# A change to a kernel

A Trainium2 kernel in raw Bass. Each change is traced through the code before it is run; then its result is given, and at the end why.

## The inputs

From the reference program:

~~~python
kernel_name = 'mk_gps_d2_gnn_r8_344d21'
~~~

The reference program's inputs, by name, type and shape:

~~~text
x: float32 [1250, 1024]
src: int32 [21250]
dst: int32 [21250]
L0_gnn_rms_w: float32 [1024]
L0_gnn_W_down: float32 [1024, 256]
L0_gnn_Wl: float32 [256, 256]
L0_gnn_Wr: float32 [256, 256]
L0_gnn_att: float32 [4, 64]
L0_gnn_W_up: float32 [256, 1024]
L0_mix_Wq: float32 [1024, 1024]
L0_mix_bq: float32 [1024]
L0_mix_Wk: float32 [1024, 1024]
L0_mix_bk: float32 [1024]
L0_mix_Wv: float32 [1024, 1024]
L0_mix_bv: float32 [1024]
L0_mix_Wo: float32 [1024, 1024]
L0_mix_bo: float32 [1024]
L0_ffn_gate_w: float32 [1024, 8]
L0_ffn_w1: float32 [8, 1024, 512]
L0_ffn_w2: float32 [8, 512, 1024]
L1_gnn_W_self0: float32 [1024, 1024]
L1_gnn_W_neigh0: float32 [1024, 1024]
L1_gnn_b0: float32 [1024]
L1_gnn_W_self1: float32 [1024, 1024]
L1_gnn_W_neigh1: float32 [1024, 1024]
L1_gnn_b1: float32 [1024]
L1_mix_w_qkv: float32 [1024, 3072]
L1_mix_w_o: float32 [1024, 1024]
L1_ffn_Wg: float32 [1024, 8]
L1_ffn_W1: float32 [8, 1024, 256]
L1_ffn_W2: float32 [8, 256, 1024]
~~~

## The kernel

This version passes the check below. Parts that the changes do not touch are left out, as marked.

~~~python
import math
import concourse.bass as bass
from concourse import mybir
from contextlib import ExitStack
F32 = mybir.dt.float32
F32R = mybir.dt.float32r
BF16 = mybir.dt.bfloat16
F16 = mybir.dt.float16
I32 = mybir.dt.int32
U32 = mybir.dt.uint32
ALU = mybir.AluOpType
ACT = mybir.ActivationFunctionType
AX = mybir.AxisListType
N = 1250
D = 1024
P = 128
R = 125
T = N // R
KD = D // P
CHUNKS = [(0, 418), (418, 416), (834, 416)]
SLAB = 256
NSLAB = D // SLAB
BANK = 512
# ... lines 24 to 26 left out
    def __init__(self, eng, sem, base=0):
        self.eng, self.sem, self.base, self.count = eng, sem, base, 0
# ... lines 29 to 32 left out
class Phase:
# ... lines 34 to 42 left out
    def sb(self, name, shape, dt):
        return self.ctx.enter_context(self.nc.sbuf_tensor(f"{self.name}_{name}", shape, dt))
    def ps(self, name, shape, dt=F32):
        return self.ctx.enter_context(self.nc.psum_tensor(f"{self.name}_{name}", shape, dt))
    def sem(self, name):
        self.held.append(self.nc.alloc_semaphore(f"{self.name}_{name}"))
        return self.held[-1]
# ... lines 50 to 74 left out
def norm_phase(nc, name, src, act_hi, act_lo, ident, dst=None, rms=None, normalize=True, load=None, fill=None):
    with Phase(nc, name) as ph:
# ... lines 77 to 88 left out
        s_out = ph.sems("out", 2)
        s_link, s_sq, s_rms, s_rdev = ph.sem("link"), ph.sem("sq"), ph.sem("rms"), ph.sem("rdev")
        rows = src.rearrange("(t p) c -> t p c", p=R)
        out_rows = dst.rearrange("(t p) c -> t p c", p=R) if dst is not None else None
        with nc.Block() as block:
            @block.sync
            def _(sp):
# ... lines 96 to 104 left out
                for t in range(T):
                    if dst is not None:
                        sp.wait_ge(s_y, t + 1)
                        sp.dma_start(out_rows[t], y[:, t % 2, :]).then_inc(s_out[t % 2], 16)
                if dst is not None:
                    for h in range(2):
                        sp.wait_ge(s_out[h], 16 * (T // 2) + 16)
            @block.vector
            def _(dve):
                dve.sem_inc(s_lo, 1)
                with dve.Fori(0, T // 2) as i:
                    link = Link(dve, s_link, 2 * 6 * i)
                    if normalize:
                        for h in range(2):
# ... lines 119 to 132 left out
                            if dst is not None:
                                dve.wait_ge(s_out[h], 16 * i + 16)
# ... lines 135 to 138 left out
                    for h in range(2):
                        dve.wait_ge(s_hi, 2 * i + h + 1)
                        for b in range(2):
                            cols = slice(4 * b, 4 * b + 4)
# ... lines 143 to 182 left out
            def _(pe):
                def pair(i):
                    for h in range(2):
# ... lines 186 to 190 left out
                        for k in range(KD):
                            cols = slice(k * P, (k + 1) * P)
# ... lines 193 to 202 left out
HID = 256
# ... lines 204 to 211 left out
COUNT_BATCHES = 6 * RING
DEEP = 4
# ... lines 214 to 218 left out
def mm3(pe, out, lhs, rhs, first, last):
    pe.matmul(out, lhs[0], rhs[0], start=first, stop=False)
    pe.matmul(out, lhs[0], rhs[1], start=False, stop=False)
    return pe.matmul(out, lhs[1], rhs[0], start=False, stop=last)
# ... lines 223 to 238 left out
def gat_project_phase(nc, act_hi, act_lo, rms, weights, xl, xr, loops, fill):
    with Phase(nc, "proj") as ph:
# ... lines 241 to 248 left out
        bank = [ph.ps(f"bank{b}", [P, BANK]) for b in range(4)]
        s_gain = ph.sem("scaled")
        s_whi, s_wlo = ph.sem("whi"), ph.sem("wlo")
        s_mm, s_hi, s_lo = ph.sem("mm"), ph.sem("hi"), ph.sem("lo")
        s_xm, s_xo, s_st = ph.sem("xm"), ph.sem("xo"), ph.sems("st", 2)
        units = [(m, c) for m in range(KH) for c in range(len(CHUNKS))]
        with nc.Block() as block:
            @block.sync
            def _(sp):
                for t in range(T):
                    sp.wait_ge(s_xo, t + 1)
                    for j, x in enumerate((xl, xr)):
                        sp.dma_start(x[t * R:(t + 1) * R, :], out[:, t % 2, j * HID:(j + 1) * HID]) \
                            .then_inc(s_st[t % 2], 16)
                for h in range(2):
                    sp.wait_ge(s_st[h], 32 * T // 2)
# ... lines 265 to 268 left out
            def _(dve):
# ... lines 270 to 273 left out
                dve.tensor_tensor(wd_lo[:, :, :], wd[:, :, :], wd_hi[:, :, :].bitcast(F32), ALU.subtract) \
                   .then_inc(s_wlo, 1)
                dve.wait_ge(s_whi, 2)
                dve.tensor_tensor(wlr_lo[:, :, :], wlr[:, :, :], wlr_hi[:, :, :].bitcast(F32), ALU.subtract) \
                   .then_inc(s_wlo, 1)
# ... lines 279 to 285 left out
                for t in range(T):
                    dve.wait_ge(s_xm, t + 1)
                    if t >= 2:
                        dve.wait_ge(s_st[t % 2], 32 * (t // 2))
# ... lines 290 to 297 left out
            def _(act):
# ... lines 299 to 302 left out
                for u, (m, c) in enumerate(units):
                    o, n = CHUNKS[c]
                    act.wait_ge(s_mm, u + 1)
                    act.activation(d_hi[:, m, o:o + n], bank[u % 4][:, 0:n], ACT.Copy).then_inc(s_hi, 1)
            @block.tensor
            def _(pe):
                pe.wait_ge(s_wlo, 1)
                for u, (m, c) in enumerate(units):
# ... lines 311 to 317 left out
                    ins.then_inc(s_mm, 1)
                pe.wait_ge(s_wlo, 2)
# ... lines 320 to 330 left out
        self.src, self.dst, self.att, self.xl, self.xr = src, dst, att, xl, xr
# ... lines 332 to 362 left out
    def turns(self, dve, first, g=None):
# ... lines 364 to 369 left out
        def batch(b, u, last=False):
# ... lines 371 to 404 left out
        self.edges, self.dve, self.first, self.g = edges, dve, first, g
# ... lines 406 to 425 left out
def count_phase(nc, src, dst, ident, at, deg_inv, edges):
    with Phase(nc, "count") as ph:
        rows_i = ph.sb("rows_i", [PAIRS, 2, 2 * R], I32)
        rows = ph.sb("rows", [PAIRS, 2, 2 * R], F32)
# ... lines 430 to 434 left out
        first = ph.sb("first", [T, 2], F32)
# ... lines 436 to 439 left out
        before = ph.sb("before", [T, T], F32)
# ... lines 441 to 446 left out
        nil = ph.sb("nil", [R, N], BF16)
# ... lines 448 to 453 left out
        s_rows, s_f, s_tr, s_ends = ph.sem("rows"), ph.sem("f"), ph.sem("tr"), ph.sem("ends")
        s_iota, s_link, s_lim, s_pl = ph.sem("iota"), ph.sem("link"), ph.sem("lim"), ph.sem("pl")
        s_num, s_base, s_span = ph.sem("num"), ph.sem("base"), ph.sem("span")
        s_nil, s_const = ph.sem("nil"), ph.sem("const")
        s_hot, s_used, s_a, s_cp = ph.sem("hot"), ph.sem("used"), ph.sem("a"), ph.sem("cp")
        s_at, s_sb, s_st = ph.sem("at"), ph.sem("sb"), ph.sem("st")
# ... lines 460 to 463 left out
        with nc.Block() as block:
            @block.sync
            def _(sp):
# ... lines 467 to 469 left out
                for t in range(T):
                    sp.wait_ge(s_sb, t + 1)
                    sp.dma_start(at.rearrange("b p d -> p b d")[:, :, t * R:(t + 1) * R], a_tr[:, :, :]) \
                        .then_inc(s_st, 16)
                sp.wait_ge(s_st, 16 * T)
            @block.gpsimd
            def _(pool):
# ... lines 477 to 481 left out
                pool.memset(nil[:, :], 0.0).then_inc(s_nil, 1)
# ... lines 483 to 487 left out
            def _(dve):
# ... lines 489 to 524 left out
                todo = edges.turns(dve, 0)
# ... lines 526 to 547 left out
            def _(act):
                for t in range(T):
# ... lines 550 to 554 left out
                    if t:
                        act.wait_ge(s_st, 16 * t)
# ... lines 557 to 562 left out
            def _(pe):
# ... lines 564 to 579 left out
                pe.wait_ge(s_nil, 1)
# ... lines 581 to 604 left out
def gat_phase(nc, scores, at, xl, ident, w_up, bias, part, dst):
    with Phase(nc, "gat") as ph:
# ... lines 607 to 613 left out
        res = ph.sb("res", [R, 2, HID], F32)
# ... lines 615 to 618 left out
        rows_sb = ph.sb("rows", [R, DEEP, D], F32)
# ... lines 620 to 622 left out
        s_x, s_one = ph.sem("x"), ph.sem("one")
        s_sc, s_cnt, s_loop, s_top = ph.sems("sc", DEEP), ph.sems("cnt", DEEP), ph.sem("loop"), ph.sem("top")
        s_p, s_pt, s_w, s_o = ph.sem("p"), ph.sem("pt"), ph.sem("w"), ph.sem("o")
        s_res, s_rt, s_hi, s_lo, s_link = ph.sem("res"), ph.sem("rt"), ph.sem("hi"), ph.sem("lo"), ph.sem("link")
        s_raw, s_uhi, s_ulo, s_bias = ph.sem("raw"), ph.sem("uhi"), ph.sem("ulo"), ph.sem("bias")
        s_rows, s_biased, s_up, s_add, s_st = ph.sems("rows", DEEP), ph.sem("biased"), ph.sem("up"), ph.sem("add"), ph.sems("st", DEEP)
# ... lines 629 to 639 left out
        with nc.Block() as block:
            @block.sync
            def _(sp):
# ... lines 643 to 648 left out
                def rows(t):
                    if t >= DEEP:
                        sp.wait_ge(s_st[t % DEEP], 16 * (t // DEEP))
                    sp.dma_start(rows_sb[:, t % DEEP, :], part[t * R:(t + 1) * R, :]).then_inc(s_rows[t % DEEP], 16)
                def store(t):
                    sp.wait_ge(s_add, 2 * t + 2)
                    sp.dma_start(dst[t * R:(t + 1) * R, :], rows_sb[:, t % DEEP, :]).then_inc(s_st[t % DEEP], 16)
# ... lines 656 to 673 left out
                for s in range(DEEP):
                    sp.wait_ge(s_st[s], 16 * ((T - 1 - s) // DEEP + 1))
            @block.gpsimd
            def _(pool):
                pool.memset(vals[:, :, :, HD:XW], 1.0).then_inc(s_one, 1)
# ... lines 679 to 683 left out
            def _(dve):
# ... lines 685 to 720 left out
                def add(t, h, c):
                    dve.wait_ge(s_biased, t + 1)
                    dve.wait_ge(s_up, 2 * t + c + 1)
                    cols = slice(c * BANK, (c + 1) * BANK)
                    dve.tensor_tensor(rows_sb[:, h, cols], pr[0:R, :], rows_sb[:, h, cols], ALU.add).then_inc(s_add, 1)
# ... lines 726 to 782 left out
            def _(pe):
# ... lines 784 to 806 left out
                def product(t, c):
                    pe.wait_ge(s_lo, t + 1)
                    if c:
                        pe.wait_ge(s_add, 2 * t + 1)
                    for k in range(KH):
                        ins = mm3(pe, pr[0:R, :], [x[:, k, :] for x in gat], [x[:, k, c * BANK:(c + 1) * BANK] for x in up],
                                  k == 0, k == KH - 1)
                    ins.then_inc(s_up, 1)
# ... lines 815 to 834 left out
                pe.wait_ge(s_one, 1)
# ... lines 836 to 839 left out
PAIR = 2 * HD
SLABS = D // PAIR
MHEADS = D // HD
NC = len(CHUNKS)
QW = CHUNKS[0][1]
WCHUNKS = 6
EDGE_STEPS = {23: (1, 4, 7, 10, 14, 17), 17: (1, 4, 7, 10, 14, 16)}
def mix_phase(nc, name, act_hi, act_lo, wq, wk, wv, biases, sum_eps, flip, ident, mixt, z, edges=None):
# ... lines 848 to 855 left out
    with Phase(nc, name) as ph:
# ... lines 857 to 867 left out
        one = ph.sb("one", [R, PAIR], F32)
        nil = ph.sb("nil", [P, QW], BF16)
# ... lines 870 to 873 left out
        bank = [ph.ps(f"bank{b}", [P, BANK]) for b in range(4)]
# ... lines 875 to 879 left out
        s_y, s_val, s_lo, s_wlo, s_sum, s_slo = (ph.sem(x) for x in ("y", "val", "lo", "wlo", "sum", "slo"))
        s_neg = ph.sem("neg")
        s_st, s_nil, s_one, s_zero = ph.sems("st", NC), ph.sem("nil"), ph.sem("one"), ph.sem("zero")
# ... lines 883 to 913 left out
        with nc.Block() as block:
            @block.sync
            def _(sp):
                def load(g):
                    cols = slice(g * PAIR, (g + 1) * PAIR)
                    for j, m in enumerate((wk, wv, wq)):
                        if flip:
                            if g:
                                sp.wait_ge(s_w, w_at(g - 1, 2 * j + 2))
                            sp.dma_start(raw[:, j * D:(j + 1) * D], m[cols, :]).then_inc(s_raw[j], 16)
                            continue
                        if g and j != 1:
                            sp.wait_ge(s_wlo, w_at(g - 1, 4 if j == 0 else 6))
                        to = raw[:, 2 * D:].rearrange("p (k n) -> p k n", n=PAIR) if j == 2 else \
                            raw[:, 0:2 * D].rearrange("p (k n) -> p k n", n=2 * PAIR)[:, :, j * PAIR:(j + 1) * PAIR]
                        sp.dma_start(to, m[:, cols].rearrange("(k p) n -> p k n", p=P)).then_inc(s_raw[j], 16)
# ... lines 930 to 935 left out
                for j in range(NC):
                    sp.sem_inc(s_st[j], 16)
# ... lines 938 to 943 left out
                for g in range(SLABS):
# ... lines 945 to 948 left out
                    for j, (o, n) in enumerate(CHUNKS):
                        sp.wait_ge(s_num, num_at(g, j + 1))
                        sp.dma_start(mixt[g * P:(g + 1) * P, o:o + n], num[:, j, 0:n]).then_inc(s_st[j], 16)
                for j in range(NC):
                    sp.wait_ge(s_st[j], 16 * SLABS + 16)
            @block.gpsimd
            def _(pool):
                pool.memset(nil[:, :], 0.0).then_inc(s_nil, 1)
                pool.memset(one[:, :], 1.0).then_inc(s_one, 1)
# ... lines 958 to 961 left out
            def _(dve):
# ... lines 963 to 1019 left out
                def weights(count, c, b):
                    dve.wait_ge(s_whi, count)
                    hi, lo = w_part(c)
                    dve.tensor_tensor(lo, w_raw(c, b), hi.bitcast(F32), ALU.subtract).then_inc(s_wlo, 1)
                def slab(g, seq):
                    if has_y:
                        dve.wait_ge(s_val, val_at(g, 0))
                        dve.tensor_scalar(bias_now[:, 0:1], bias_q[:, bass.ds(g, 1)], -1.0, None, ALU.mult)
                        dve.tensor_scalar(bias_now[:, 1:2], bias_q[:, bass.ds(g, 1)], 1.0, None, ALU.add) \
                           .then_inc(s_bnow, 1)
                        dve.wait_ge(s_bias, 32 * g + 32)
                    todo = edges.turns(dve, COUNT_BATCHES, g) if edges is not None else None
                    for i in range(len(seq) + 2):
                        if i < len(seq):
                            start(g, *seq[i])
                        first = i >= 2 and seq[i - 2][0] == "pair"
                        if first:
                            finish(g, *seq[i - 2])
                        if 1 <= i <= len(seq):
                            middle(g, *seq[i - 1])
                        if i >= 2 and not first:
                            finish(g, *seq[i - 2])
                        if todo is not None and i in EDGE_STEPS[len(seq)]:
                            todo.step()
# ... lines 1044 to 1046 left out
                dve.wait_ge(s_one, 1)
                dve.tensor_copy(kv[0][:, :, 2 * PAIR:], one[:, :].unsqueeze(1).to_broadcast([R, T, PAIR]))
                dve.tensor_scalar(kv[1][:, :, 2 * PAIR:], one[:, :].unsqueeze(1).to_broadcast([R, T, PAIR]), 0.0, None,
# ... lines 1050 to 1057 left out
                with dve.Fori(0, SLABS - 1) as g:
                    slab(g, steps)
                at = banks(last_steps)
                slab(SLABS - 1, last_steps)
                dve.wait_ge(s_den, 1)
                for j in range(NC):
                    dve.wait_ge(s_st[j], 16 * SLABS + 16)
                for j, (o, n) in enumerate(CHUNKS):
# ... lines 1066 to 1072 left out
            def _(act):
                def start(g, kind, j):
                    if kind in ("kv", "q"):
                        u, (p, n) = unit(kind, j), width(kind, j)
                        from_, more = bank[at[kind, j][0]][0:p, 0:n], {}
                        if kind == "q":
                            act.wait_ge(s_q, NC * g + j + 1)
# ... lines 1080 to 1094 left out
                    elif kind == "w":
                        if not flip:
                            if j < 4:
                                act.wait_ge(s_kv, T * g + T)
                            else:
                                act.wait_ge(s_q, NC * g + NC)
# ... lines 1101 to 1103 left out
                    elif kind == "n":
                        n = CHUNKS[j][1]
                        act.wait_ge(s_n, NC * g + j + 1)
                        act.wait_ge(s_st[j], 16 * g + 16)
                        act.activation(num[:, j, 0:n], bank[at[kind, j][0]][:, 0:n], ACT.Copy).then_inc(s_num, 1)
                def finish(g, kind, j):
                    if kind in ("kv", "q"):
# ... lines 1111 to 1115 left out
                        elif has_y:
                            act.activation(kv[0][:, j, 0:n], y[0:R, u % 3, 0:n], ACT.Copy).then_inc(s_hi, 1)
                        else:
                            act.activation(kv[0][:, j, 0:PAIR], y[0:R, u % 3, 0:PAIR], ACT.Copy)
                            act.activation(kv[0][:, j, PAIR:n], bank[at[kind, j][0]][0:R, PAIR:n], ACT.Copy) \
                               .then_inc(s_hi, 1)
                    elif kind == "pair":
                        act.wait_ge(s_sum, g + 1)
                        act.activation(sums[0][:, :], sums_f[:, :], ACT.Copy).then_inc(s_shi, 1)
                def weights(count, c, b):
                    if flip:
                        act.wait_ge(s_w, count)
                    act.activation(w_part(c)[0], w_raw(c, b), ACT.Copy).then_inc(s_whi, 1)
                def slab(g, seq):
                    for i in range(len(seq) + 1):
                        late = i < len(seq) and seq[i][0] == "n"
                        if i < len(seq) and not late:
                            start(g, *seq[i])
                        if i >= 1:
                            finish(g, *seq[i - 1])
                        if late:
                            start(g, *seq[i])
                act.sem_inc(s_num, NC)
# ... lines 1139 to 1144 left out
                with act.Fori(0, SLABS - 1) as g:
                    slab(g, steps)
                at = banks(last_steps)
                slab(SLABS - 1, last_steps)
# ... lines 1149 to 1151 left out
            def _(pe):
                def free(g, before):
                    if before is None:
# ... lines 1155 to 1158 left out
                    elif kind == "kv":
                        pe.wait_ge(s_lo, lo_at(g, unit(kind, j) + 1))
                    elif kind == "q":
                        pe.wait_ge(s_val, val_at(g, unit(kind, j) + 1))
                    elif kind == "w":
                        pe.wait_ge(s_wlo, w_at(g + 1, j + 1))
                    else:
                        pe.wait_ge(s_num, num_at(g, j + 1))
                def transpose(c, b):
                    for i in range(4):
                        k = 4 * (c % 2) + i
                        ins = pe.transpose(bank[b][:, i * P:(i + 1) * P],
                                           raw[:, (c // 2) * D + k * P:(c // 2) * D + (k + 1) * P], ident[:, :])
                    ins.then_inc(s_w, 1)
                def slab(g, seq, at):
                    pe.wait_ge(s_wlo, w_at(g, WCHUNKS))
                    pe.wait_ge(s_num, num_at(g, 0))
                    for kind, j in seq:
                        if (kind, j) in at:
                            b, before = at[kind, j]
                            out = bank[b]
                            free(g, before)
                        if kind == "kv":
                            rows = slice(j * R, (j + 1) * R)
                            for k in range(KD):
                                ins = mm3(pe, out[0:R, 0:2 * PAIR], (act_hi[:, k, rows], act_lo[:, k, rows]),
                                          [x[:, k, :] for x in w_kv], k == 0, k == KD - 1)
                            ins.then_inc(s_kv, 1)
                        elif kind == "q":
                            o, n = CHUNKS[j]
                            for k in range(KD):
                                ins = mm3(pe, out[:, 0:n], [x[:, k, :] for x in w_q],
                                          (act_hi[:, k, o:o + n], act_lo[:, k, o:o + n]), k == 0, k == KD - 1)
                            ins.then_inc(s_q, 1)
                        elif kind == "w" and flip:
                            if j % 2 == 0:
                                pe.wait_ge(s_raw[j // 2], 16 * g + 32)
                            transpose(j, b)
                        elif kind == "pair":
                            pe.wait_ge(s_lo, lo_at(g, unit("kv", T - 1) + 1))
                            for t in range(T):
                                ins = mm3(pe, pkv[:, 0:2 * PAIR], [x[:, t, 0:PAIR] for x in kv],
                                          [x[:, t, PAIR:] for x in kv], t == 0, t == T - 1)
                            ins.then_inc(s_pair, 1)
                        elif kind == "n":
                            o, n = CHUNKS[j]
                            if j == 0:
                                pe.wait_ge(s_slo, g + 2)
                                pe.wait_ge(s_lo, lo_at(g, NU))
                            mm3(pe, out[:, 0:n], [x[:, 0:PAIR] for x in sums], [x[:, o:o + n] for x in q], True, True) \
                                .then_inc(s_n, 1)
                            for a, b_ in ((0, 0), (0, 1), (1, 0)):
                                pe.matmul(den[:, j, 0:n], sums[a][:, PAIR:], q[b_][:, o:o + n], start=False, stop=False)
                if flip:
                    for c in range(WCHUNKS):
                        if c % 2 == 0:
                            pe.wait_ge(s_raw[c // 2], 16)
                        if c >= 4:
                            pe.wait_ge(s_wlo, c - 3)
                        transpose(c, c % 4)
                pe.wait_ge(s_nil, 1)
                for j, (o, n) in enumerate(CHUNKS):
                    pe.matmul(den[:, j, 0:n], nil[:, 0:MHEADS], nil[:, 0:n], start=True, stop=False)
                with pe.Fori(0, SLABS - 1) as g:
                    slab(g, steps, banks(steps))
                slab(SLABS - 1, last_steps, banks(last_steps))
                for j, (o, n) in enumerate(CHUNKS):
                    ins = pe.matmul(den[:, j, 0:n], nil[:, 0:MHEADS], nil[:, 0:n], start=False, stop=True)
                ins.then_inc(s_den, 1)
def output_phase(nc, name, act_hi, act_lo, mixt, z, wo, flip, ident, resid, dst, edges=None):
    WC = 4
    DEEP = 4
    with Phase(nc, name) as ph:
        part = ph.sb("part", [P, DEEP, N], F32)
        head_f = ph.sb("head_f", [MHEADS, D], F32)
        head = ph.sb("head", [MHEADS, D], F32R)
# ... lines 1235 to 1244 stand in the diff
            if flip:
                i, half = c // 2, c % 2
                return wide[c % NC][:, :].rearrange("p (k n) -> p k n", n=P), \
# ... lines 1248 to 1253 stand in the diff
                def slab(g):
                    cols = slice(g * SLAB, (g + 1) * SLAB)
                    if g:
                        if flip:
                            sp.wait_ge(s_w, WC * g)
                        else:
                            sp.wait_ge(s_wlo, WC * g)
                    if flip:
                        sp.dma_start(raw[:, :].rearrange("p (i k) -> p i k", i=2),
                                     wo[cols, :].rearrange("(i p) k -> p i k", p=P)).then_inc(s_raw, 16)
                    else:
                        sp.dma_start(raw[:, :].rearrange("p (k n) -> p k n", n=SLAB),
                                     wo[:, cols].rearrange("(k p) n -> p k n", p=P)).then_inc(s_raw, 16)
# ... lines 1267 to 1273 stand in the diff
                    if k >= DEEP:
                        sp.wait_ge(s_plo, k - DEEP + 1)
# ... lines 1276 to 1296 stand in the diff
                                   base=0, pattern=[[1, D]], channel_multiplier=-HD).then_inc(s_one, 1)
                pool.wait_ge(s_one, 2)
                pool.affine_select(out=head_f[:, :], in_=head_f[:, :], compare_op=ALU.is_ge, fill=0.0,
                                   base=HD - 1, pattern=[[-1, D]], channel_multiplier=HD).then_inc(s_one, 1)
                if edges is not None:
                    edges.gpsimd(pool, MIX_END, BATCHES)
            @block.vector
            def _(dve):
                def split(g, c):
                    dve.wait_ge(s_whi, WC * g + c + 1)
                    whole, (hi, lo) = chunk(c, g % 2)
                    dve.tensor_tensor(lo, whole, hi.bitcast(F32), ALU.subtract).then_inc(s_wlo, 1)
                dve.wait_ge(s_one, 3)
                dve.tensor_copy(head[:, :], head_f[:, :]).then_inc(s_head, 1)
                for c in range(WC):
# ... lines 1312 to 1318 stand in the diff
                        dve.wait_ge(s_zb, k + 1)
                        for j, (o, n) in enumerate(CHUNKS):
                            ins = dve.tensor_tensor(part[:, k % DEEP, o:o + n], part[:, k % DEEP, o:o + n], wide[j][:, 0:n],
                                                    ALU.mult)
                        ins.then_inc(s_scaled, 1)
                    if k:
# ... lines 1325 to 1339 stand in the diff
                while todo is not None and todo.left():
                    todo.step()
            @block.scalar
            def _(act):
                def split(g, c):
                    if flip:
                        act.wait_ge(s_w, WC * g + c + 1)
                    else:
                        act.wait_ge(s_raw, 16 * (g + 1))
                        if g >= 2:
                            act.wait_ge(s_mm, T * (g - 1))
                    whole, (hi, lo) = chunk(c, g % 2)
                    act.activation(hi, whole, ACT.Copy).then_inc(s_whi, 1)
                for c in range(WC):
                    split(0, c)
                for k in range(KD):
                    act.wait_ge(s_scaled, k + 1)
                    act.activation(act_hi[:, k, :], part[:, k % DEEP, :], ACT.Copy).then_inc(s_phi, 1)
                for g in range(1, NSLAB):
                    for c in range(WC):
                        split(g, c)
            @block.tensor
            def _(pe):
                def transpose(g, c):
                    pe.wait_ge(s_raw, 16 * (g + 1))
                    n = WC * g + c
                    if c >= NC:
                        pe.wait_ge(s_wlo, n - NC + 1)
                    elif g:
                        pe.wait_ge(s_wlo, WC * g)
                    i, half = c // 2, c % 2
                    for k in range(4):
                        at = i * D + (4 * half + k) * P
                        ins = pe.transpose(wide[c % NC][:, k * P:(k + 1) * P], raw[:, at:at + P], ident[:, :])
                    ins.then_inc(s_w, 1)
                if flip:
# ... lines 1376 to 1383 stand in the diff
                        for s in range(2):
# ... lines 1385 to 1403 stand in the diff
LIST = 3
PARTS = 5
CAPR = CAP0 // LIST
H0 = 512
KH0 = H0 // P
CAP1 = N // E_N
H1 = 256
KH1 = H1 // P
BLOCKS = N // P + E_N
def exact_exp(dve, link, x, whole, rest, poly):
    every = (slice(None),) * 3
    n, bits = whole[:, 0, :, :], whole[:, 1, :, :]
    link(dve.tensor_scalar(x[every], x[every], -87.0, None, ALU.max))
    link(dve.tensor_scalar(n, x[every], 1.0 / math.log(2.0), None, ALU.mult))
    link(dve.tensor_copy(poly[every], n))
    ln2 = 0.693359375
    dve.tensor_scalar(bits, poly[every], 127.0, None, ALU.add)
    link(dve.scalar_tensor_tensor(rest[every], poly[every], -ln2, x[every], ALU.mult, ALU.add))
    link(dve.scalar_tensor_tensor(rest[every], poly[every], ln2 - math.log(2.0), rest[every], ALU.mult, ALU.add))
    dve.tensor_scalar(bits, bits, 23, None, ALU.logical_shift_left)
    link(dve.tensor_scalar(poly[every], rest[every], 1.0 / math.factorial(10), None, ALU.mult))
    for k in range(9, 0, -1):
        link(dve.scalar_tensor_tensor(poly[every], poly[every], 1.0 / math.factorial(k), rest[every], ALU.add, ALU.mult))
    link(dve.scalar_tensor_tensor(x[every], poly[every], 1.0, bits.bitcast(F32), ALU.add, ALU.mult))
def gate_steps(ph, nc, ident):
    gate = ph.sb("gate", [P, KD, E_N], F32)
    g_hi, g_lo = (ph.sb(f"gate_{s}", [P, KD, E_N], F32R) for s in ("hi", "lo"))
    prob = ph.sb("prob", [R, T, E_N], F32)
    top = ph.sb("gtop", [R, T], F32)
    score = ph.sb("score_t", [E_N, N], F32)
    wide_ps = ph.ps("wide", [E_N, NC, BANK])
    ps = ph.ps("gates", [R, T, E_N])
    whole = ph.sb("whole", [R, 2, T, E_N], I32)
    rest = ph.sb("rest", [R, T, E_N], F32)
    poly = ph.sb("poly", [R, T, E_N], F32)
    s_g, s_ghi, s_glo, s_mm = ph.sem("g_in"), ph.sem("g_hi"), ph.sem("g_lo"), ph.sem("g_mm")
# ... lines 1440 to 1442 left out
    def scalar(act):
        act.wait_ge(s_g, 16)
        act.activation(g_hi[:, :, :], gate[:, :, :], ACT.Copy).then_inc(s_ghi, 1)
        for j, (o, n) in enumerate(CHUNKS):
            act.wait_ge(s_mm, j + 1)
            act.activation(score[:, o:o + n], wide_ps[:, j, 0:n], ACT.Copy).then_inc(s_score, 1)
    def tensor(pe, act_hi, act_lo):
        pe.wait_ge(s_glo, 1)
        for j, (o, n) in enumerate(CHUNKS):
            for k in range(KD):
                ins = mm3(pe, wide_ps[:, j, 0:n], (g_hi[:, k, :], g_lo[:, k, :]),
                          (act_hi[:, k, o:o + n], act_lo[:, k, o:o + n]), k == 0, k == KD - 1)
            ins.then_inc(s_mm, 1)
        pe.wait_ge(s_score, NC)
        for t in range(T):
            ins = pe.transpose(ps[:, t, :], score[:, t * R:(t + 1) * R], ident[0:E_N, 0:E_N])
        ins.then_inc(s_turned, 1)
    def vector(dve):
# ... lines 1461 to 1465 left out
        link(dve.tensor_reduce(top[:, :], ps[:, :, :], AX.X, ALU.max))
        link(dve.tensor_tensor(prob[:, :, :], ps[:, :, :], wide, ALU.subtract))
# ... lines 1468 to 1490 left out
        ins = pe.matmul(out[:, :, :], under[:, :], mask[:, :, :], start=True, stop=False)
# ... lines 1492 to 1498 left out
def pick_steps(ph, nc, prob, s_prob, most):
# ... lines 1500 to 1509 left out
    pcnt = ph.ps("pcnt", [R, T, E_N])
    prank = ph.ps("prank", [R, T, E_N])
# ... lines 1512 to 1558 left out
        ins = pe.transpose(pt[:, t // 4, (t % 4) * R:(t % 4 + 1) * R], x[:, t, :], ident[0:R, 0:R])
# ... lines 1560 to 1563 left out
        ins = dve.tensor_copy(out[:, 4 * b * R:4 * b * R + n], pt[:, b, 0:n])
    return ins
def choose_phase(nc, act_hi, act_lo, gate_w, ident, chosen, share):
    with Phase(nc, "choose") as ph:
        prob, s_prob, _, g_sync, g_scalar, g_tensor, g_vector = gate_steps(ph, nc, ident)
        picked, before, p_pool, p_tensor, p_vector = pick_steps(ph, nc, prob, s_prob, CAP0)
# ... lines 1570 to 1579 left out
        pb = ph.ps("pb", [R, T, E_N])
        pc = ph.ps("pc", [CAPR, LIST, E_N, PARTS])
        s_iota, s_mask, s_place, s_at = ph.sem("iota"), ph.sem("mask"), ph.sem("place"), ph.sem("at")
        nil = ph.sb("nil", [R, LIST * E_N * PARTS], BF16)
        s_nil, s_list = ph.sem("nil"), ph.sem("list")
        s_hot, s_used, s_got, s_link = ph.sem("hot"), ph.sem("used"), ph.sem("got"), ph.sem("link")
        with nc.Block() as block:
# ... lines 1587 to 1590 left out
            def _(pool):
                p_pool(pool)
                pool.memset(nil[:, :], 0.0).then_inc(s_nil, 1)
# ... lines 1594 to 1600 left out
            def _(pe):
                g_tensor(pe, act_hi, act_lo)
# ... lines 1603 to 1607 left out
                pe.wait_ge(s_nil, 1)
# ... lines 1609 to 1618 left out
                pe.matmul(every, nil[:, 0:CAPR], nil[:, :], start=False, stop=True).then_inc(s_list, 1)
# ... lines 1620 to 1650 left out
def expert_phase(nc, y, chosen, share, w1, w2, ident, dst):
    with Phase(nc, "expert") as ph:
        now = ph.sb("now", [CAPR, 2, LIST], I32)
        rows = ph.sb("rows", [CAPR, 2, LIST, D], F32)
# ... lines 1655 to 1667 left out
        s_o, s_out, s_add, s_turn = ph.sem("o"), ph.sem("out"), ph.sem("add"), ph.sem("turn")
        OUTS = [(j, c) for j in range(LIST) for c in range(D // BANK)]
        NO = len(OUTS)
        with nc.Block() as block:
# ... lines 1672 to 1683 left out
            def _(pool):
# ... lines 1685 to 1690 left out
                for e in range(E_N):
# ... lines 1692 to 1697 left out
                    for j in range(LIST):
                        pool.wait_ge(s_out, NO * (e + 1) + 2 * (j + 1))
# ... lines 1700 to 1704 left out
            def _(dve):
# ... lines 1706 to 1708 left out
                def split(e):
                    dve.wait_ge(s_ahi, e + 1)
                    dve.tensor_tensor(a[1][:, :, :].rearrange("p k h -> p (k h)"), raw[:, 0, :],
                                      a[0][:, :, :].rearrange("p k h -> p (k h)").bitcast(F32), ALU.subtract) \
                       .then_inc(s_alo, 1)
                def expert(e, h, last=False):
# ... lines 1715 to 1732 left out
                    for i, (j, c) in enumerate(OUTS):
                        dve.wait_ge(s_o, NO * e + i + 1)
                        dve.tensor_scalar(out[:, j, c * BANK:(c + 1) * BANK], po[i % 4][0:CAPR, :],
                                          share[:, j, bass.ds(e, 1)], None, ALU.mult).then_inc(s_out, 1)
                dve.sem_inc(s_out, NO)
# ... lines 1738 to 1745 left out
            def _(act):
                def split(e):
                    act.wait_ge(s_raw[0], 16 * e + 16)
                    act.activation(a[0][:, :, :].rearrange("p k h -> p (k h)"), raw[:, 0, :], ACT.Copy).then_inc(s_ahi, 1)
# ... lines 1750 to 1770 left out
            def _(pe):
                def expert(e, h, turn):
# ... lines 1773 to 1782 left out
                    for m in range(KH0):
                        cols = slice(m * P, (m + 1) * P)
# ... lines 1785 to 1790 left out
                    for i, (j, c) in enumerate(OUTS):
                        if i < 4:
                            pe.wait_ge(s_out, NO * (e + 1))
                        else:
                            pe.wait_ge(s_out, NO * (e + 1) + i - 3)
                        toks, cols = slice(j * CAPR, (j + 1) * CAPR), slice(c * BANK, (c + 1) * BANK)
# ... lines 1797 to 1803 left out
def sage_phase(nc, name, act_hi, act_lo, at, deg_inv, w_self, w_neigh, bias, resid, dst):
    with Phase(nc, name) as ph:
# ... lines 1806 to 1809 left out
        add = ph.sb("add", [R, 2, SLAB], F32)
# ... lines 1811 to 1816 left out
        s_cnt, s_bias, s_raw, s_whi, s_wlo = ph.sem("cnt"), ph.sem("bias"), ph.sem("raw"), ph.sem("whi"), ph.sem("wlo")
        s_zm, s_zhi, s_zlo = ph.sem("zm"), ph.sem("zhi"), ph.sem("zlo")
        s_add, s_sum, s_own, s_agg = ph.sems("add", 2), ph.sem("sum"), ph.sem("own"), ph.sem("agg")
        s_part, s_tot, s_out, s_st = ph.sem("part"), ph.sem("tot"), ph.sem("out"), ph.sems("st", 2)
        tiles = NSLAB * T
        def store(sp, u):
            g, t = u // T, u % T
            sp.wait_ge(s_out, u + 1)
            sp.dma_start(dst[t * R:(t + 1) * R, g * SLAB:(g + 1) * SLAB], out[:, u % 2, :]).then_inc(s_st[u % 2], 16)
        with nc.Block() as block:
            @block.sync
            def _(sp):
                def slab(s):
                    if s:
                        sp.wait_ge(s_wlo, s)
                    m = (w_neigh, w_self)[s % 2]
                    sp.dma_start(raw[:, :, :], m[:, s // 2 * SLAB:(s // 2 + 1) * SLAB].rearrange("(k p) n -> p k n", p=P)) \
                        .then_inc(s_raw, 16)
# ... lines 1835 to 1839 left out
                for u in range(tiles):
                    g, t = u // T, u % T
                    rows, cols = slice(t * R, (t + 1) * R), slice(g * SLAB, (g + 1) * SLAB)
# ... lines 1843 to 1846 left out
                    if resid is not None:
                        if u >= 2:
                            sp.wait_ge(s_part, u - 1)
                        sp.dma_start(add[:, u % 2, :], resid[rows, cols]).then_inc(s_add[u % 2], 16)
# ... lines 1851 to 1853 left out
                for h in range(2):
                    sp.wait_ge(s_st[h], 16 * tiles // 2)
# ... lines 1856 to 1865 left out
            def _(dve):
                def split(s):
                    dve.wait_ge(s_whi, s + 1)
                    dve.tensor_tensor(w[s % 2][1][:, :, :], raw[:, :, :], w[s % 2][0][:, :, :].bitcast(F32), ALU.subtract) \
                       .then_inc(s_wlo, 1)
# ... lines 1871 to 1873 left out
                for g in range(NSLAB):
# ... lines 1875 to 1879 left out
                    for t in range(T):
# ... lines 1881 to 1889 left out
                        dve.tensor_tensor(own[:, u % 2, :], pown[u % 2][:, 0:SLAB], more, ALU.add).then_inc(s_part, 1)
                        dve.wait_ge(s_part, u + 1)
                        dve.wait_ge(s_agg, u + 1)
                        if u >= 2:
                            dve.wait_ge(s_st[u % 2], 16 * (u // 2))
# ... lines 1895 to 1897 left out
                        if resid is None:
                            dve.wait_ge(s_tot, u + 1)
                            dve.tensor_scalar(out[:, u % 2, :], own[:, u % 2, :], 0.0, None, ALU.max).then_inc(s_out, 1)
                        else:
                            dve.wait_ge(s_tot, u + 1)
                            dve.sem_inc(s_out, 1)
# ... lines 1904 to 1906 left out
            def _(act):
                def split(s):
                    act.wait_ge(s_raw, 16 * (s + 1))
                    act.activation(w[s % 2][0][:, :, :], raw[:, :, :], ACT.Copy).then_inc(s_whi, 1)
                split(0)
                split(1)
                for g in range(NSLAB):
                    for t in range(T):
                        u = T * g + t
                        act.wait_ge(s_zm, u + 1)
                        act.activation(z[0][:, t, :], pz[u % 4][:, 0:SLAB], ACT.Copy).then_inc(s_zhi, 1)
# ... lines 1918 to 1923 left out
            def _(pe):
                for g in range(NSLAB):
                    pe.wait_ge(s_wlo, 2 * g + 1)
# ... lines 1927 to 1935 left out
                    pe.wait_ge(s_wlo, 2 * g + 2)
# ... lines 1937 to 1954 left out
def assign_phase(nc, act_hi, act_lo, gate_w, ident, slots, expert_of):
    with Phase(nc, "assign") as ph:
# ... lines 1957 to 1960 left out
        one = ph.sb("one", [R, T], F32)
# ... lines 1962 to 1964 left out
        first = ph.sb("first", [R, T], F32)
# ... lines 1966 to 1969 left out
        before = ph.sb("before", [E_N, E_N], F32)
# ... lines 1971 to 1977 left out
        ps = ph.ps("ps", [R, BANK])
# ... lines 1979 to 1983 left out
        with nc.Block() as block:
# ... lines 1985 to 2012 left out
            def _(pe):
# ... lines 2014 to 2019 left out
                pe.matmul(ps[0:E_N, 0:2], before[:, :], size[:, 2:4], start=True, stop=True).then_inc(s_start, 1)
# ... lines 2021 to 2027 left out
            def _(dve):
# ... lines 2029 to 2063 left out
                dve.tensor_copy(slot[:, :], ps[:, 2:2 + T]).then_inc(s_row, 1)
# ... lines 2065 to 2068 left out
def block_phase(nc, y, x, slots, expert_of, w1, w2, ident, dst):
    DEEP = 3
    with Phase(nc, "block") as ph:
        now = ph.sb("now", [P, BLOCKS, 2], F32)
        rows = ph.sb("rows", [P, DEEP, D], F32)
# ... lines 2074 to 2088 left out
        s_zero, s_whi, s_wlo = ph.sem("zero"), ph.sem("whi"), ph.sem("wlo")
        s_tr, s_thi, s_tlo = ph.sem("tr"), ph.sem("thi"), ph.sem("tlo")
        s_h, s_gelu, s_ht, s_hhi, s_hlo = ph.sem("h"), ph.sem("gelu"), ph.sem("ht"), ph.sem("hhi"), ph.sem("hlo")
        s_o, s_out, s_st = ph.sem("o"), ph.sem("out"), ph.sems("st", 2)
        def gathered(n):
            return 16 * (n // DEEP + 1)
        with nc.Block() as block:
            @block.sync
            def _(sp):
                sp.dma_start(now[:, :, :], slots.rearrange("(b p) c -> p b c", p=P)).then_inc(s_now, 16)
                for n in range(BLOCKS):
                    h = n % 2
                    e = sp.value_load(expert_of[0:1, n:n + 1], min_val=0, max_val=E_N - 1)
                    if n >= 2:
                        sp.wait_ge(s_wlo, 2 * (n - 2) + 1)
                    sp.dma_start(raw[:, h, 0, :].rearrange("p (k h) -> p k h", h=H1),
                                 w1[bass.ds(e, 1)].rearrange("e (k p) h -> p (e k) h", p=P)).then_inc(s_raw[0][h], 16)
                    if n >= 2:
                        sp.wait_ge(s_wlo, 2 * (n - 2) + 2)
# ... lines 2108 to 2110 left out
            def _(pool):
                def offset(n):
                    return bass.IndirectOffsetOnAxis(ap=now[:, n, 0:1].bitcast(U32), axis=0)
                def gather(n):
                    h = n % DEEP
                    if n >= DEEP:
                        pool.wait_ge(s_tr, n - DEEP + 1)
                        pool.wait_ge(s_out, n - DEEP + 1)
# ... lines 2119 to 2127 left out
                for n in range(BLOCKS):
                    if n + DEEP - 1 < BLOCKS:
                        gather(n + DEEP - 1)
                    pool.wait_ge(s_out, n + 1)
                    pool.indirect_dma_start(dst, offset(n), out[:, n % 2, :], None, bounds_check=N - 1,
                                            oob_is_err=False).then_inc(s_st[n % 2], 16)
                pool.wait_ge(s_st[0], 16 * ((BLOCKS + 1) // 2))
                pool.wait_ge(s_st[1], 16 * (BLOCKS // 2))
# ... lines 2136 to 2163 left out
            def _(dve):
                def weights(n, j):
                    h = n % 2
                    dve.wait_ge(s_whi, 2 * n + j + 1)
                    dve.tensor_tensor(w[1][:, h, j, :], raw[:, h, j, :], w[0][:, h, j, :].bitcast(F32), ALU.subtract) \
                       .then_inc(s_wlo, 1)
# ... lines 2170 to 2179 left out
                for n in range(BLOCKS):
# ... lines 2181 to 2190 left out
                    if n >= 2:
                        dve.wait_ge(s_st[h], 16 * (n // 2))
                    for c in range(2):
                        cols = slice(c * BANK, (c + 1) * BANK)
                        ins = dve.scalar_tensor_tensor(out[:, h, cols], po[h][:, c, :], now[:, n, 1:2],
                                                       keep[:, n % DEEP, cols], ALU.mult, ALU.add)
                    ins.then_inc(s_out, 1)
# ... lines 2198 to 2200 left out
            def _(pe):
                def flip(n):
# ... lines 2203 to 2211 left out
                for n in range(BLOCKS):
                    h = n % 2
                    pe.wait_ge(s_tlo, n + 1)
                    pe.wait_ge(s_wlo, 2 * n + 1)
# ... lines 2216 to 2230 left out
                    pe.wait_ge(s_wlo, 2 * n + 2)
                    if n >= 2:
                        pe.wait_ge(s_out, n - 1)
# ... lines 2234 to 2320 left out
~~~

## The check

Each version is built for the chip and then run in the instruction-level simulator with its race detector on. The run must end, and the outputs must be finite and agree with the reference within bounds. A version can fail by a data race, a semaphore race, a deadlock, NaN or inf, wrong values, a read of memory that it has not written, or a refusal by the build. The simulator fills memory that was never written with NaN and refuses most reads of bytes that still belong to an earlier tile. The race detector takes semaphore waits and drains, with what follows from them, as order. Queue order serves between TensorE's matmuls and transposes, except in the row-tile case below; on another engine it does not order a compute instruction's write after an earlier compute instruction's read, whatever the distance. It also counts as data races, when nothing orders them, two engines on one PSUM bank and 32-partition quadrant, reads included; two matmuls from different row tiles of one tiling mode into one bank and quadrant; and two Pool instructions in which different Q7 cores both read or both write the same 16 partitions, the cores being counted from each operand's start partition. A wait on an engine's compute instruction covers its earlier compute instructions. Most reads of SBUF or PSUM bytes last written under another tensor's name are refused, padding included.

## Change 1, to the kernel above

~~~diff
--- before.py
+++ after.py
@@ -1235,10 +1235,11 @@
         raw = ph.sb("raw", [P, 2 * D], F32)
         w = [[ph.sb(f"w{h}_{s}", [P, KD, SLAB], F32R) for s in ("hi", "lo")] for h in range(2)]
         res = ph.sb("res", [R, 2, T, SLAB], F32)
-        bank = [ph.ps(f"bank{b}", [P, BANK]) for b in range(4)]
+        nil = ph.sb("nil", [P, BANK], BF16)
+        bank = [ph.ps(f"bank{b}", [P, BANK]) for b in range(T // 2)]
         wide = [ph.ps(f"wide{b}", [P, BANK]) for b in range(NC)]
         s_part, s_scaled, s_phi, s_plo = ph.sems("part", DEEP), ph.sem("scaled"), ph.sem("phi"), ph.sem("plo")
-        s_one, s_head, s_zb = ph.sem("one"), ph.sem("head"), ph.sem("zb")
+        s_one, s_head, s_zb, s_nil = ph.sem("one"), ph.sem("head"), ph.sem("zb"), ph.sem("nil")
         s_raw, s_w, s_whi, s_wlo = ph.sem("raw"), ph.sem("w"), ph.sem("whi"), ph.sem("wlo")
         s_res, s_mm, s_out, s_st = ph.sems("res", 2), ph.sem("mm"), ph.sem("out"), ph.sems("st", 2)
         def chunk(c, h):
@@ -1248,6 +1249,8 @@
                     [x[:, 4 * half:4 * half + 4, i * P:(i + 1) * P] for x in w[h]]
             return raw[:, c * BANK:(c + 1) * BANK].rearrange("p (k n) -> p k n", n=SLAB), \
                 [x[:, 2 * c:2 * c + 2, :] for x in w[h]]
+        def product(t):
+            return bank[t % (T // 2)][0:R, (t // (T // 2)) * SLAB:(t // (T // 2) + 1) * SLAB]
         with nc.Block() as block:
             @block.sync
             def _(sp):
@@ -1267,7 +1270,7 @@
                 def rows(g):
                     cols = slice(g * SLAB, (g + 1) * SLAB)
                     if g >= 2:
-                        sp.wait_ge(s_st[g % 2], 16 * (g // 2))
+                        sp.wait_ge(s_st[g % 2], 32 * (g // 2))
                     sp.dma_start(res[:, g % 2, :, :], resid[:, cols].rearrange("(t p) n -> p t n", p=R)) \
                         .then_inc(s_res[g % 2], 16)
                 for k in range(KD):
@@ -1276,21 +1279,24 @@
                     sp.dma_start(part[:, k % DEEP, :], mixt[k * P:(k + 1) * P, :]).then_inc(s_part[k % DEEP], 16)
                     if k == 0:
                         slab(0)
+                slab(1)
                 rows(0)
-                slab(1)
                 for g in range(NSLAB):
                     if g + 1 < NSLAB:
                         rows(g + 1)
                     if g + 2 < NSLAB:
                         slab(g + 2)
-                    sp.wait_ge(s_out, T * (g + 1))
                     cols = slice(g * SLAB, (g + 1) * SLAB)
-                    sp.dma_start(dst[:, cols].rearrange("(t p) n -> p t n", p=R), res[:, g % 2, :, :]) \
-                        .then_inc(s_st[g % 2], 16)
+                    for half in range(2):
+                        tiles = slice(half * (T // 2), (half + 1) * (T // 2))
+                        sp.wait_ge(s_out, T * g + tiles.stop)
+                        sp.dma_start(dst[:, cols].rearrange("(t p) n -> p t n", p=R)[:, tiles, :],
+                                     res[:, g % 2, tiles, :]).then_inc(s_st[g % 2], 16)
                 for h in range(2):
-                    sp.wait_ge(s_st[h], 16 * NSLAB // 2)
+                    sp.wait_ge(s_st[h], 32 * NSLAB // 2)
             @block.gpsimd
             def _(pool):
+                pool.memset(nil[:, :], 0.0).then_inc(s_nil, 1)
                 pool.memset(head_f[:, :], 1.0).then_inc(s_one, 1)
                 pool.wait_ge(s_one, 1)
                 pool.affine_select(out=head_f[:, :], in_=head_f[:, :], compare_op=ALU.is_ge, fill=0.0,
@@ -1312,7 +1318,7 @@
                     split(0, c)
                 todo = edges.turns(dve, MIX_END) if edges is not None else None
                 for k in range(KD + 1):
-                    if todo is not None and k:
+                    if todo is not None and k in (2, 4, 6, 8):
                         todo.step()
                     if k < KD:
                         dve.wait_ge(s_part[k % DEEP], 16 * (k // DEEP + 1))
@@ -1325,15 +1331,17 @@
                         dve.wait_ge(s_phi, k)
                         dve.tensor_tensor(act_lo[:, k - 1, :], part[:, (k - 1) % DEEP, :], act_hi[:, k - 1, :].bitcast(F32),
                                           ALU.subtract).then_inc(s_plo, 1)
+                for c in range(WC):
+                    split(1, c)
                 for g in range(NSLAB):
                     for t in range(T):
                         u = T * g + t
-                        if g + 1 < NSLAB and t in (2, 4, 6, 8):
+                        if 0 < g < NSLAB - 1 and t in (2, 4, 6, 8):
                             split(g + 1, t // 2 - 1)
                         if t == 0:
                             dve.wait_ge(s_res[g % 2], 16 * (g // 2 + 1))
                         dve.wait_ge(s_mm, u + 1)
-                        dve.tensor_tensor(res[:, g % 2, t, :], bank[u % 4][0:R, 0:SLAB], res[:, g % 2, t, :], ALU.add) \
+                        dve.tensor_tensor(res[:, g % 2, t, :], product(t), res[:, g % 2, t, :], ALU.add) \
                            .then_inc(s_out, 1)
                         if todo is not None and u % 3 == 2 and todo.left():
                             todo.step()
@@ -1376,8 +1384,7 @@
                     for c in range(WC):
                         transpose(0, c)
                     pe.wait_ge(s_wlo, WC)
-                pe.wait_ge(s_head, 1)
-                for k in range(KD):
+                def factors(k):
                     if k:
                         pe.wait_ge(s_scaled, k)
                     for j, (o, n) in enumerate(CHUNKS):
@@ -1385,19 +1392,41 @@
                             ins = pe.matmul(wide[j][:, 0:n], head[:, k * P:(k + 1) * P], z[s][:, o:o + n],
                                             start=s == 0, stop=s == 1)
                     ins.then_inc(s_zb, 1)
-                pe.wait_ge(s_plo, KD)
-                for g in range(NSLAB):
+                def part_product(g, t, k, first, last):
+                    rows = slice(t * R, (t + 1) * R)
+                    return mm3(pe, product(t), (act_hi[:, k, rows], act_lo[:, k, rows]), [x[:, k, :] for x in w[g % 2]],
+                               first, last)
+                pe.wait_ge(s_head, 1)
+                factors(0)
+                pe.wait_ge(s_nil, 1)
+                for b in bank:
+                    pe.matmul(b[0:R, :], nil[:, 0:R], nil[:, :], start=True, stop=False)
+                for k in range(KD):
+                    if k + 1 < KD:
+                        factors(k + 1)
+                    elif flip:
+                        pe.wait_ge(s_scaled, KD)
+                        for c in range(NC):
+                            transpose(1, c)
+                    if k == 0:
+                        pe.wait_ge(s_wlo, WC)
+                    pe.wait_ge(s_plo, k + 1)
+                    for t in range(T):
+                        part_product(0, t, k, False, False)
+                if flip:
+                    for c in range(NC, WC):
+                        transpose(1, c)
+                for b in bank:
+                    ins = pe.matmul(b[0:R, :], nil[:, 0:R], nil[:, :], start=False, stop=True)
+                ins.then_inc(s_mm, T)
+                for g in range(1, NSLAB):
                     pe.wait_ge(s_wlo, WC * (g + 1))
                     for t in range(T):
-                        u = T * g + t
                         if flip and g + 1 < NSLAB and t in (1, 3, 5, 7):
                             transpose(g + 1, t // 2)
-                        if u >= 4:
-                            pe.wait_ge(s_out, u - 3)
-                        rows = slice(t * R, (t + 1) * R)
+                        pe.wait_ge(s_out, T * (g - 1) + t + 1)
                         for k in range(KD):
-                            ins = mm3(pe, bank[u % 4][0:R, 0:SLAB], (act_hi[:, k, rows], act_lo[:, k, rows]),
-                                      [x[:, k, :] for x in w[g % 2]], k == 0, k == KD - 1)
+                            ins = part_product(g, t, k, k == 0, k == KD - 1)
                         ins.then_inc(s_mm, 1)
 E_N = 8
 CAP0 = 2 * N // E_N
~~~

### Trace

1. The diff, in order.
 - Allocation: adds `nil` [128, 512] BF16 (1 KiB per partition) and `s_nil`; `bank` goes from 4 to T // 2 = 5 tiles, beside 3 `wide` tiles.
 - `product(t)`: bank t % 5, rows 0:125, columns 0:256 for t < 5 and 256:512 for t >= 5.
 - Sync: `slab(1)` moves before `rows(0)`; each slab's store is split into two DMAs; `s_st` thresholds double.
 - Pool: memset of `nil`.
 - Vector: `todo.step()` at k = 2, 4, 6, 8; split(1) moves ahead of the output loop; the add reads `product(t)`.
 - PE: factors run one k ahead; slab 0 accumulates k by k in all five banks after a zero matmul; one increment of T on `s_mm`; slabs 1 to 3 wait on `s_out` by tile.

2. Space and operands. Each [128, 512] F32 PSUM tile is 2 KiB, one bank; 5 + 3 = 8 banks, exactly what the Trainium skill gives per partition. `nil` grows SBUF by 1 KiB; the full total rests on lines left out. The zero matmul has K = 128, 125 stationary columns and 512 moving columns, so it fits one bank. `mix_phase` likewise opens a group with BF16 zeros and continues it in F32R.

3. `nil`'s writer: `pool.memset(nil[:, :], 0.0).then_inc(s_nil, 1)`; PE runs `pe.wait_ge(s_nil, 1)` before the first read. Closed under the right name.

4. Does slab 0 lose partial sums, with two products per bank open at once? The zero matmul with start=True covers all 512 columns, so it clears the bits of the bank and then sets them in every column. All `part_product(0, ...)` calls pass first=False, so they add. Tiles 0 and 5 use disjoint columns of bank 0. In the PSUM page's terms of the Trainium skill, one first_mm per bank followed by adds is sound. The closing zero matmul adds 0. Values hold.

5. For later slabs tile t + 5 starts with k == 0, which clears the bank's bits while tile t's data is already complete. Only bits are cleared, so tile t's finished sum stays. No loss here.

6. Does the k pipeline hang? `factors(0)` gives zb 1; vector scales part 0 (scaled 1); `factors(1)` waits s_scaled 1. Then PE waits s_plo 1, which vector gives at k = 1 after zb 2, already issued by PE. At a middle trip k = 3, `factors(4)` waits scaled 4 and then plo 4; vector reaches plo 4 at k = 4 after zb 5, supplied by factors(4). At k = 7, plo 8 comes from vector's k = 8 trip. Part loads for k >= 4 wait plo k - 3, with no cycle.

7. Flip at k = 7: `pe.wait_ge(s_scaled, KD)` frees the `wide` banks, then transpose(1, 0..2) wait s_raw 32 and s_wlo 4. `slab(1)` waits s_w 4, met by transpose(0, ...). transpose(1, 3) waits s_wlo 5, from vector's split(1, 0), which needs whi 5, which needs s_w 5. All three transposes precede it, so it closes. Without flip, slab(1) waits s_wlo 4, met early.

8. Stores. Slab g waits s_out 10g + 5 and then 10g + 10; two DMAs give 32 per slab. `rows(2)` waits s_st[0] >= 32, both halves of slab 0, and rows(3) waits s_st[1] >= 32. The final wait is 32 * 4 // 2 = 64 per semaphore, two slabs each. Full sums only, so partial DMA counts cannot satisfy them.

9. Weights. Vector splits chunk set 1 before the loop, set 2 at g = 1 and set 3 at g = 2; PE's waits are s_wlo 8, 12, 16. Scalar's split(2) without flip waits s_mm >= 10, which the single `ins.then_inc(s_mm, T)` after slab 0's last matmul supplies, so w[0] is no longer being read. With flip the s_w wait comes from transposes issued after slab 0's products.

10. PSUM reuse between vector and PE: can PE write a bank that vector still reads? Slab 0 ends with s_mm = 10 at once, so vector runs u = 0..9 with no further PE wait. Each add reads `product(t)`: u = 0 reads bank 0 columns 0:256, u = 5 reads bank 0 columns 256:512. PE at g = 1, t = 0 waits s_wlo 8, given by vector before its output loop, then `pe.wait_ge(s_out, T * (g - 1) + t + 1)`, which is s_out >= 1. That proves only that u = 0 is read. It then writes bank 0 columns 0:256, while vector's read of bank 0 for u = 5 is covered only by s_out >= 6.

11. Is there another order between that write and the read of u = 5? Vector's wait for u = 5 is s_mm >= 6, satisfied by slab 0's 10; PE's wait stops at 1. With flip, transpose(2, 0) comes only at t = 1, after tile 0. Nothing orders the two. The columns are disjoint, but bank and quadrants (partitions 0 to 124) are the same. The Trainium skill says a PE write and a VectorE read in one bank and quadrant collide even at different addresses, and the check counts them as a race.

12. The same happens inside a slab. At g = 1, t = 5 PE writes bank 0 after s_out >= 6, while vector's read of u = 10, also bank 0, ends with s_out = 11. The intervening tiles u = 11..14 ask only for s_out >= 2..5, so that pair is unordered too. At g = 3 the same gap recurs: t = 5 needs s_out >= 26 while the read of u = 30 finishes at 31.

13. Weighing. Accumulation, the increments and the waits for progress hold on the printed lines; the left-out edge steps cannot order PE against vector here. The missing order between PE's slab 1 writes and vector's reads of the other half of the same bank stands on every schedule for a detector that follows waits. It is met first at the start of slab 1. The forecast is a data race by PSUM bank conflict.

Verdict before the run: it fails with a data race (chance of passing: 4 in 100).

### Result

The version failed with a data race.

~~~text
PsumBankConflict: PSUM bank conflict (core 0): DVE READ(out0_bank0) and the earlier PE WRITE(out0_bank0) both use PSUM bank 0, partitions 0-31, and nothing orders them: the earlier instruction is PE instruction #4447 and engine DVE is only synchronized with PE instructions through #4423.
Prior Instruction I-6502 :  PE Matmult out=[dt.float32@out0_bank0_set:[[512, 125], [1, 256]]] in=[dt.float32r@out0_w1_hi_set+1792:[[2048, 128], [1, 256]], dt.float32r@layer0_act_lo_set+8750:[[10000, 128], [1, 125]]] start_tensor_calc=False stop_tensor_calc=True tile_size=(128, 128) tile_position=(0, 0)  update:S[out0_mm]++1
Current Instruction I-5837 : DVE TensorTensor wait:S[out0_mm]>=6 out=[dt.float32@out0_res_set+1280:[[5120, 125], [1, 256]]] in=[dt.float32@out0_bank0_set+256:[[512, 125], [1, 256]], dt.float32@out0_res_set+1280:[[5120, 125], [1, 256]]] op=AluOpType.add  update:S[out0_out]++1
~~~

## Trying a fix

Steps 10 and 11 found it: PE's I-6502 finishes g = 1, t = 0 in `out0_bank0`; DVE's I-5837, waiting only `out0_mm` >= 6, reads its column 256 for u = 5. The wait must cover the previous tile in the bank, five back, which mends step 12 too.

~~~diff
--- before.py
+++ after.py
@@ -1425,5 +1425,5 @@
                         if flip and g + 1 < NSLAB and t in (1, 3, 5, 7):
                             transpose(g + 1, t // 2)
-                        pe.wait_ge(s_out, T * (g - 1) + t + 1)
+                        pe.wait_ge(s_out, T * (g - 1) + t + T // 2 + 1)
                         for k in range(KD):
                             ins = part_product(g, t, k, k == 0, k == KD - 1)
~~~

With u = 10g + t, PE now waits for s_out >= u - 4, so the read of u - 5, the last in that bank, is done. Vector needs only s_mm up to u - 4 for it, already issued, and the splits before it need transposes from earlier tiles, so no cycle arises. The remaining risk is a fault hidden behind the first, likely in left-out edge steps; the printed waits elsewhere close. Chance of passing: 89 in 100.

The patched version passed the check.

The run confirms the forecast: the race is gone and none that it hid showed in the simulator; the patched version was not run on a chip. The read that the message shows spans columns 256 to 511. The patch cures the fault and adds no more order than the shared bank needs. What it gives up is the overlap in which PE filled one half of a bank while vector read the other; the rest of the change stays. The forecast's doubt about left-out edge steps was only a guess.

## Why change 1 failed

The rule is in the check's text and on the PSUM page that step 4 names: two engines on one bank and quadrant need an order, whatever the columns. Before the change each bank held one tile at a time, and `pe.wait_ge(s_out, u - 3)` covered the read of the tile four back.

A chip is exposed too: that page measures a TensorE write against a VectorE read in one bank and quadrant as `PSUM_COLLISION`.

The trace in hindsight. The forecast was right, and steps 10 and 11 decided it.

Step 2's space total and its comparison with `mix_phase` (the F32R dtypes there) rested on left-out lines; the build settles the space.

Step 12's second fault is sound by the code, though the message does not report it. The patched version lacks it: tile 5 now waits for 11 in slab 1 and 31 in slab 3.

The pass, with the accumulation and store scheme kept, bears out steps 4 and 6 to 8 for the simulator, for whichever settings of `flip` the check builds.

To carry over. When a change packs two output tiles into one PSUM bank, recompute each matmul's wait so that it covers the other engine's earlier reads anywhere in the same bank and quadrant, not only those of the columns about to be overwritten.
